# A change to a kernel

A Trainium2 kernel in raw Bass. Each change is traced through the code before it is run; then its result is given, and at the end why.

## The inputs

From the reference program:

~~~python
kernel_name = 'mk_gnn_resnorm_d4_gnn_r8_2e389d'
~~~

The reference program's inputs, by name, type and shape:

~~~text
x: float32 [12500, 32]
src: int32 [200000]
dst: int32 [200000]
edge_attr_10: float32 [200000, 10]
edge_attr_3: float32 [200000, 3]
edge_attr_5: float32 [200000, 5]
edge_weight: float32 [200000]
edge_weight1: float32 [200000, 1]
L0_gnn_W: float32 [6, 8, 8]
L1_gnn_lambda_max: float32 [1]
L1_gnn_cheb_W: float32 [96, 32]
L1_gnn_cheb_b: float32 [32]
L1_gnn_gat_W_src: float32 [32, 32]
L1_gnn_gat_b_src: float32 [32]
L1_gnn_gat_W_dst: float32 [32, 32]
L1_gnn_gat_b_dst: float32 [32]
L1_gnn_gat_attn: float32 [1, 32]
L2_gnn_W1: float32 [10, 16]
L2_gnn_W2: float32 [16, 896]
~~~

## The kernel

This version passes the check below. Parts that the changes do not touch are left out, as marked.

~~~python
from contextlib import ExitStack
import math
import concourse.bass as bass
from concourse import mybir
F32 = mybir.dt.float32
F16 = mybir.dt.float16
BF16 = mybir.dt.bfloat16
I32 = mybir.dt.int32
U8 = mybir.dt.uint8
F8 = mybir.dt.float8e3
ALU = mybir.AluOpType
ACT = mybir.ActivationFunctionType
AX = mybir.AxisListType
P = 128
D = 32
M = 8
LOG_P = 7
EPS = 1e-5
BIG = 1e30
DEEP = -200.0
GRP = 56
SUB = 28
CAP = 32
HL, HR = 2 * GRP, GRP
RC = 12
RUN = 7
CELL_ONE = 4.0
def shapes(n_nodes, n_edges):
    nj = -(-n_nodes // P)
    t = -(-(-(-n_edges // P)) // 784) * 784
    return nj, t
def chain(engine, sem, start):
    count = [0]
    def link(instruction):
        count[0] += 1
        instruction.then_inc(sem, 1)
        engine.wait_ge(sem, start + count[0])
    return link, count
def gnn_kernel(nc, x, src, dst, emb_t, attr3, attr5, edge_w, edge_w1, l0_w, lam, cheb_w, cheb_b,
               gat_ws, gat_bs, gat_wd, gat_bd, gat_attn, w1, w2, out):
    NJ = x.shape[1]
    T = src.shape[1]
    ROWS = P * NJ
    EP = P * T
    C_SUM = 98
    C_MSG = 56
    assert T % (2 * C_SUM) == 0 and T % (2 * C_MSG) == 0
    JB = 14
    BLOCKS = NJ // JB
    assert NJ % JB == 0 and JB * (D + 1) <= 512
    BT = T // GRP
    assert BT * GRP == T and GRP % SUB == 0 and SUB < CAP < GRP < 2 * CAP
    NS = T // SUB
    CHUNKS = BT + NJ
    ROUNDS = [list(range(c, min(c + RC, CHUNKS))) for c in range(0, CHUNKS, RC)]
    CELLS = CHUNKS * P * ROWS
    SPARE = -(-CELLS // 2 ** 18) * 2 ** 18
    assert EP <= 2 ** 18
    LAST_W = len(ROUNDS[-1])
    LAST_C = ROUNDS[-1][0]
    assert NJ % RUN == 0 and all((c * 171) >> 11 == c // RC for c in range(CHUNKS))
    SLOTS = 4
    TX = HL + T + HR
# ... lines 64 to 70 stand in the diff
    top = ExitStack()
    with top:
        def keep(name, shape, dt=F32):
            return top.enter_context(nc.sbuf_tensor(name, shape, dt))
        level = {}
        def signal(name):
            sem = top.enter_context(nc.semaphore(name))
            level[id(sem)] = 0
            return sem
        def at(sem, count):
            return level[id(sem)] + count
        def close(sem, count):
            level[id(sem)] += count
        src_rows = nc.dram_tensor("src_rows", [P, T], I32).ap()
        table_l0 = nc.dram_tensor("table_l0", [ROWS, 112], F32).ap()
        table = nc.dram_tensor("table", [ROWS, D], F32).ap()
        table_fd = nc.dram_tensor("table_fd", [ROWS, D], F32).ap()
        scanned_rows = nc.dram_tensor("scanned_rows", [EP, D], F32).ap()
        gat_rows = nc.dram_tensor("gat_rows", [EP, D + 2], F32).ap()
        start_rows = nc.dram_tensor("start_rows", [EP, D], F32).ap()
        hidden = nc.dram_tensor("hidden", [P, T, 16], F32).ap()
        unit = nc.dram_tensor("unit", [P, T // C_MSG, 3, C_MSG], F32).ap()
        adj = nc.dram_tensor("adj", [SPARE + EP, 1], U8).ap()
        adj_flat = adj.rearrange("n a -> (n a)")
        ov_rows = nc.dram_tensor("ov_rows", [ROWS, D], F32).ap()
        over_rows = nc.dram_tensor("over_rows", [P * BT, D], F32).ap()
        cell_rows = nc.dram_tensor("cell_rows", [EP], I32).ap()
        worth_rows = nc.dram_tensor("worth_rows", [EP], U8).ap()
        dense_rows = nc.dram_tensor("dense_rows", [ROWS, D], F32).ap()
        x_cur = keep("x_cur", [P, NJ, D])
        same = keep("same", [P, T])
        end_i = keep("end_i", [P, NJ], I32)
        start_i = keep("start_i", [P, NJ], I32)
        nonempty = keep("nonempty", [P, NJ])
        dinv = keep("dinv", [P, NJ])
        cross_lo = keep("cross_lo", [P, P])
        cross_hi = keep("cross_hi", [P, NJ])
        first_f = keep("first_f", [P, 1])
        last_f = keep("last_f", [P, 1])
        first_row = keep("first_row", [P, 1], I32)
        ident = keep("ident", [P, P])
        ones = keep("ones", [P, P])
        iota_f = keep("iota_f", [P, P])
        eps = keep("eps", [P, 1])
        tail = keep("tail", [P, D + 1])
        fill = keep("fill", [P, D])
        lam_c = keep("lam_c", [P, 6])
        agg = keep("agg", [P, NJ * (D + 1)])
        spread = keep("spread", [P, NJ * (D + 1)])
        stat = keep("stat", [P, NJ, 4])
        sq = keep("sq", [P, NJ, D])
        osame = keep("osame", [P, NS])
# ... lines 123 to 128 stand in the diff
        w_terms = keep("w_terms", [P, 3 * 16 * M], F16)
        w_vec = keep("w_vec", [P, 16 * M], BF16)
        w_unit = keep("w_unit", [P, 2])
        ident_h = keep("ident_h", [P, P], F16)
        ident_b = keep("ident_b", [P, P], BF16)
        key = spread[:, 0:TX].bitcast(I32)
        own_cell = sq[:].rearrange("p j f -> p (j f)")[:, 0:T].bitcast(I32)
        spare = sq[:].rearrange("p j f -> p (j f)")[:, T:2 * T].bitcast(I32)
        repeat = agg[:, 0:T // 2].bitcast(BF16)
        later = agg[:, T // 2:T].bitcast(BF16)
        equal = agg[:, T:T + (T + GRP) // 2].bitcast(BF16)
        s_in = signal("s_in")
        s_v = signal("s_v")
        s_pool = signal("s_pool")
        s_pe = signal("s_pe")
        s_act = signal("s_act")
        s_vdone = signal("s_vdone")
        s_write = signal("s_write")
        agg_blank = signal("agg_blank")
        s_agg = signal("s_agg")
        adj_zero = signal("adj_zero")
        keys_made = signal("keys_made")
# ... lines 151 to 157 stand in the diff
        s_tp = signal("s_tp")
        s_xt = signal("s_xt")
        s_mm = signal("s_mm")
        s_ev = signal("s_ev")
        free = [signal(f"free{b}") for b in range(2)]
        cells_in = [signal(f"cells_in{b}") for b in range(SLOTS)]
        cells_used = signal("cells_used")
        split = signal("split")
        evicted = signal("evicted")
        crossed_made = signal("crossed_made")
        crossed_free = signal("crossed_free")
        over_put = signal("over_put")
        over_turned = signal("over_turned")
        over_summed = signal("over_summed")
        rows_out = signal("rows_out")
        sums_blank = signal("sums_blank")
        extra_in = signal("extra_in")
        over_out = signal("over_out")
        over_back = signal("over_back")
        loaded = [signal(f"loaded{b}") for b in range(2)]
        stored = [signal(f"stored{b}") for b in range(2)]
        def gather_signals(tag):
            return [signal(f"gathered_{tag}{b}") for b in range(2)]
        def row_gather(pool, dest, table_ap, index):
            return pool.indirect_dma_start(out=dest, out_offset=None, in_=table_ap,
                                           in_offset=bass.IndirectOffsetOnAxis(ap=index, axis=0))
        def scans(v, buf, mask, carry, n):
            for f in range(n):
                last = v.tensor_tensor_scan(buf[:, :, f], mask, buf[:, :, f], carry[:, f:f + 1],
                                            ALU.mult, ALU.add)
            return last
        def prepare(lo_f, hi_f, iota_b):
            with ExitStack() as st:
                def sb(name, shape, dt=F32):
                    return st.enter_context(nc.sbuf_tensor(name, shape, dt))
                dst_x = sb("dst_x", [P, TX], I32)
                src_x = sb("src_x", [P, TX], I32)
                dst_f = sb("dst_f", [P, TX])
                dst_lo = sb("dst_lo", [P, TX], I32)
                dst_hi = sb("dst_hi", [P, TX], I32)
                src_lo = sb("src_lo", [P, TX], I32)
                src_hi = sb("src_hi", [P, TX], I32)
                over_f = src_lo[:].bitcast(F32)
                place_t = sb("place_t", [P, TX], I32)
                place_p = sb("place_p", [P, TX], I32)
                chunk = sb("chunk", [P, TX], I32)
                turn = sb("turn", [P, TX], I32)
                step = src_hi[:].bitcast(F32)
                part_f = sb("part_f", [P, TX])
                iota_i = sb("iota_i", [P, P], I32)
                prev_i = sb("prev_i", [P, 1], I32)
                next_i = sb("next_i", [P, 1], I32)
                pn = sb("pn", [P, 4])
                oc = sb("oc", [P, 4])
                orow = sb("orow", [P, NS])
                wb = sb("wb_l0", [P, 4 * 112])
                l0_rows = sb("l0_rows", [P, NJ, 112])
                xt = [sb(f"xt{b}", [P, P]) for b in range(2)]
                pt = [st.enter_context(nc.psum_tensor(f"pt{b}", [P, 512], F32)) for b in range(2)]
                po = [st.enter_context(nc.psum_tensor(f"po{b}", [P, 512], F32)) for b in range(2)]
                R3 = 1.0 / math.sqrt(3.0)
                R6 = 1.0 / math.sqrt(6.0)
                x_in = signal("x_in")
                w_zero = signal("w_zero")
                w_in = signal("w_in")
                w_scaled = signal("w_scaled")
                w_copied = signal("w_copied")
                PIECES = 5
                mid = slice(HL, HL + T)
                heads = slice(HL, HL + T, SUB)
                with nc.Block() as block:
                    @block.gpsimd
                    def _(pool):
                        nc.gpsimd.memset(dst_x[:], ROWS - 1).then_inc(s_pool, 1)
                        nc.gpsimd.memset(src_x[:], ROWS - 1).then_inc(s_pool, 1)
                        nc.gpsimd.memset(prev_i[:], -1).then_inc(s_pool, 1)
                        nc.gpsimd.memset(next_i[:], -1).then_inc(s_pool, 1)
                        nc.gpsimd.iota(iota_i[:], [[1, P]], base=0, channel_multiplier=0).then_inc(s_pool, 1)
                        nc.gpsimd.memset(ones[:], 1.0).then_inc(s_pool, 1)
                        nc.gpsimd.memset(eps[:], EPS).then_inc(s_pool, 1)
                        nc.gpsimd.iota(place_t[:].rearrange("p (t g) -> p t g", g=GRP), [[1, TX // GRP], [0, GRP]],
                                       base=-(HL // GRP), channel_multiplier=BT).then_inc(s_pool, 1)
                        pool.wait_ge(s_pool, 8)
                        nc.gpsimd.affine_select(out=ident[:], in_=ones[:], compare_op=ALU.is_equal, fill=0.0,
                                                base=0, pattern=[[-1, P]], channel_multiplier=1).then_inc(s_pool, 1)
# ... lines 243 to 303 left out
                    def _(v):
# ... lines 305 to 348 left out
                        e = slice(HL - GRP, TX)
                        V.tensor_tensor(over_f[:, e], dst_f[:, e], dst_f[:, HL - 2 * GRP:TX - GRP], ALU.is_equal)
                        link(V.scalar_tensor_tensor(part_f[:, e], place_t[:, e], -float(BT), dst_hi[:, e], ALU.add, ALU.subtract))
                        link(V.tensor_tensor(part_f[:, e], part_f[:, e], over_f[:, e], ALU.mult))
                        link(V.scalar_tensor_tensor(chunk[:, e], dst_hi[:, e], float(BT), part_f[:, e], ALU.add, ALU.add))
# ... lines 354 to 474 left out
        OV_R = (BT - 1) // RC
# ... lines 476 to 480 left out
        DYN0 = RC * (OV_R + 2) - 1 - BT
# ... lines 482 to 491 left out
        def dense_pass(tag, number, table_sb, back, cells, finish, more=False, normed=None, scatters=None):
            LOAD0 = number * PASS_LOADS
            OV_END = BT - OV_R * RC
            ORDER = AS_READY if scatters else PLAIN
            BACK = N_R if scatters else OV_R + 4
# ... lines 497 to 500 left out
            with ExitStack() as st:
                def sb(name, shape, dt=F32):
                    return st.enter_context(nc.sbuf_tensor(f"{name}_{tag}", shape, dt))
                parts = sb("parts", [P, NJ, D, 3], BF16)
                over = sb("over", [P, BT, D])
                sums = sb("sums", [P, NS, D])
                block_heads = sums[:].rearrange("p (t a) f -> p t a f", a=GRP // SUB)[:, :, 0, :]
                acc = [st.enter_context(nc.psum_tensor(f"acc_{tag}{b}", [P, RC // HELD, 512], F32)) for b in range(2)]
                crossed = [st.enter_context(nc.psum_tensor(f"crossed_{tag}{b}", [P, 512], F32)) for b in range(2)]
                summed = agg[:, 0:NJ * D].rearrange("p (j f) -> p j f", f=D)
                complete = [max(ORDER.index((BT + j) // RC) for j in range(k * JB, (k + 1) * JB)) for k in range(BLOCKS)]
                with nc.Block() as block:
                    @block.sync
                    def _(sp):
                        if scatters:
                            chunks = {0: RC, OV_R: BT, N_R - 1: BT}
                            for r in range(1, OV_R):
                                chunks[r] = RC * (r + 1)
                            for k, r in enumerate(by_node):
                                chunks[r] = sp.value_load(need_i[0:1, k:k + 1], min_val=1, max_val=BT)
                            for i, r in enumerate(ORDER):
                                sp.wait_ge(scattered, chunks[r])
                                for g in range(SLICES):
                                    cell_load(sp, cells, LOAD0 + i * SLICES + g, ORDER)
                        else:
                            for n in range(SLOTS, PASS_LOADS):
                                cell_load(sp, cells, LOAD0 + n)
                        if more:
                            for n in range(PASS_LOADS, PASS_LOADS + SLOTS):
                                cell_load(sp, cells, LOAD0 + n)
                        if normed:
                            write_blocks(sp, out, x_cur, 2, 2)
                    @block.tensor
                    def _(pe):
                        def cross(k):
                            pe.wait_ge(over_summed, at(over_summed, 2))
                            if k >= 2:
                                pe.wait_ge(crossed_free, at(crossed_free, k - 1))
                            nc.tensor.matmul(crossed[k % 2][:, 0:JB * D], ocross_lo[:], spread[:, k * JB * D:(k + 1) * JB * D],
                                             start=True, stop=True).then_inc(crossed_made, 1)
                        for t, r in enumerate(ORDER):
                            m = len(ROUNDS[r])
                            if t >= 2:
                                pe.wait_ge(evicted, at(evicted, t - 1))
                            for g in range(SLICES):
                                n = LOAD0 + t * SLICES + g
                                pe.wait_ge(cells_in[n % SLOTS], 16 * (n // SLOTS + 1))
                                if t == 0 and g % 2 == 0:
                                    pe.wait_ge(split, at(split, g // 2 + 1))
                                for i in range(RUN):
                                    j = g * RUN + i
                                    moving = parts[:, j, :, :].rearrange("p f t -> p (f t)")
                                    for c in range(m):
                                        h = c % HELD
                                        last = nc.tensor.matmul(acc[t % 2][:, c // HELD, h * 3 * D:(h + 1) * 3 * D],
                                                                cells[n % SLOTS][:, (i * m + c) * P:(i * m + c + 1) * P], moving,
                                                                start=(j == 0 and h == 0), stop=(j == NJ - 1 and (h == HELD - 1 or c == m - 1)))
                                last.then_inc(cells_used, 1)
                                if t == BACK and 2 <= g < 2 + BLOCKS:
                                    cross(g - 2)
                        if BACK == N_R:
                            for k in range(BLOCKS):
                                cross(k)
                    @block.scalar
                    def _(act):
                        act.dma_start(dense_rows.rearrange("(p j) f -> p j f", p=P), table_sb[:]).then_inc(rows_out, 16)
                        act.wait_ge(evicted, at(evicted, ORDER.index(OV_R) + 1))
                        with nc.allow_non_contiguous_dma(reason="sums of blocks, in rows"):
                            act.dma_start(over_rows.rearrange("(c p) f -> p c f", p=P), over[:]).then_inc(over_put, 16)
                        act.wait_ge(over_put, at(over_put, 16))
                        act.dma_start(over[:], over_rows.rearrange("(p t) f -> p t f", p=P)).then_inc(over_turned, 16)
                        act.wait_ge(over_out, at(over_out, 16 * NS))
                        act.dma_start(back[:], ov_rows.rearrange("(p j) f -> p j f", p=P)).then_inc(over_back, 16)
                        if normed:
                            for k in range(BLOCKS):
                                norm_root(act, block_of(k), at(s_vdone, 1 + 2 * k))
                    @block.gpsimd
                    def _(pool):
                        if scatters:
                            cell, worth = scatters
                            scatter_cells(pool, cell, worth, NEXT, T)
# ... lines 582 to 595 stand in the diff
                                                    oob_is_err=False).then_inc(over_out, 16)
                    @block.vector
                    def _(v):
                        V = nc.vector
                        link, count = chain(v, s_v, at(s_v, 0))
                        V.memset(sums[:], 0.0).then_inc(sums_blank, 1)
                        for k in range(BLOCKS):
                            js = block_of(k)
                            x, rest = table_sb[:, js, :], summed[:, js, :]
                            link(V.tensor_scalar(parts[:, js, :, 0], x, CELL_ONE, None, ALU.mult))
                            link(V.scalar_tensor_tensor(rest, x, CELL_ONE, parts[:, js, :, 0], ALU.mult, ALU.subtract))
                            link(V.tensor_copy(parts[:, js, :, 1], rest))
                            link(V.tensor_tensor(rest, rest, parts[:, js, :, 1], ALU.subtract))
                            V.tensor_copy(parts[:, js, :, 2], rest).then_inc(split, 1)
                        v.wait_ge(split, at(split, BLOCKS))
                        def parts_added(dest, i, lo, hi):
                            whole = (hi - lo) // HELD
                            for b, k, m in ((lo // HELD, whole, HELD), (hi // HELD, 1, hi % HELD)):
                                if k * m:
                                    first = b * HELD - lo
                                    last = V.tensor_reduce(
                                        dest[:, first:first + k * m, :].rearrange("p (b c) f -> p b (c f)", c=m),
                                        acc[i % 2][:, b:b + k, 0:m * 3 * D].rearrange("p b (g t) -> p b g t", t=3), AX.X, ALU.add)
                            return last
                        for step, n in STEPS:
                            if step == "cross":
                                v.wait_ge(crossed_made, at(crossed_made, n + 1))
                                if n == 0:
                                    v.wait_ge(over_back, at(over_back, 16))
                                V.tensor_tensor(back[:, block_of(n), :], back[:, block_of(n), :],
                                                crossed[n % 2][:, 0:JB * D].rearrange("p (j f) -> p j f", f=D), ALU.add).then_inc(crossed_free, 1)
                                v.wait_ge(crossed_free, at(crossed_free, n + 1))
                                if complete[n] < BACK:
                                    finish(v, link, n)
                                continue
                            v.wait_ge(cells_used, LOAD0 + SLICES * (n + 1))
                            r = ORDER[n]
                            c0, m = ROUNDS[r][0], len(ROUNDS[r])
                            if r < OV_R:
                                parts_added(over[:, c0:c0 + m, :], n, 0, m).then_inc(evicted, 1)
                            elif r > OV_R:
                                parts_added(summed[:, c0 - BT:c0 - BT + m, :], n, 0, m).then_inc(evicted, 1)
                            else:
                                parts_added(over[:, c0:BT, :], n, 0, OV_END)
                                parts_added(summed[:, 0:RC - OV_END, :], n, OV_END, m).then_inc(evicted, 1)
                                v.wait_ge(extra_in, at(extra_in, 16 * NS))
                                link(V.tensor_tensor(sums[:], sums[:], by_col(extra[:]), ALU.mult))
                                v.wait_ge(over_turned, at(over_turned, 16))
                                link(V.tensor_tensor(block_heads, block_heads, over[:], ALU.add))
                                for f in range(D):
                                    last = V.tensor_tensor_scan(sums[:, :, f], osame[:], sums[:, :, f], 0.0, ALU.mult, ALU.add)
                                last.then_inc(over_summed, 1)
                                v.wait_ge(over_summed, at(over_summed, 1))
                                V.tensor_tensor(spread[:, 0:NJ * D].rearrange("p (j f) -> p j f", f=D),
                                                ocross_hi[:].rearrange("p (j a) -> p j a", a=1).to_broadcast([P, NJ, D]),
                                                sums[:, NS - 1:NS, :].to_broadcast([P, NJ, D]), ALU.mult).then_inc(over_summed, 1)
                            if n == BACK - 1:
                                v.wait_ge(evicted, at(evicted, n + 1))
                                v.wait_ge(rows_out, at(rows_out, 16))
                            for k in range(BLOCKS):
                                if complete[k] == n >= BACK:
                                    v.wait_ge(evicted, at(evicted, n + 1))
                                    finish(v, link, k)
                        close(s_v, count[0])
                if normed:
                    close(s_vdone, 2 * BLOCKS)
                    close(s_act, BLOCKS)
                    close(s_write, 16 * BLOCKS)
                for sem, count in ((split, BLOCKS), (evicted, N_R), (crossed_made, BLOCKS),
# ... lines 665 to 690 stand in the diff
        def l0_pass(lo_f, hi_f, cell, worth):
            CH = C_MSG
            SUBS = 4
            HOTS = 2
            CS = CH // SUBS
            STACK = 8
            TILES = CH // STACK
            HALVES = ((0, 4), (4, 3))
            assert CS * SUBS == CH and STACK * TILES == CH and STACK * 10 <= P and sum(n for _, n in HALVES) == TILES
            gathered = gather_signals("l0")
            A = 1.0 / math.sqrt(10.0)
            B = 1.0 / math.sqrt(30.0)
            with ExitStack() as st:
                def sb(name, shape, dt=F32):
                    return st.enter_context(nc.sbuf_tensor(name, shape, dt))
                own_worth = sb("own_worth", [P, T], F8)
                idx = [sb(f"idx_l0{b}", [P, CH], I32) for b in range(2)]
                rows = [sb(f"g_l0{b}", [P, CH, 112]) for b in range(2)]
                a3 = [sb(f"a3_{b}", [P, CH, 3]) for b in range(2)]
                a5 = [sb(f"a5_{b}", [P, CH, 5]) for b in range(2)]
                s0 = [sb(f"s0_{b}", [P, CH]) for b in range(2)]
                scalar_sum = sb("scalar_sum", [P, CH, M])
                def term(flat):
                    return flat.rearrange("p (t o k) -> p t o k", o=M, k=3)
                terms = [term(sb(f"term{k}", [P, CH * 24])[:]) for k in range(2)]
                zf = sb("zf_l0", [P, D, CH])
                mask = sb("mask_l0", [P, D, CH])
                same0 = sb("same0_l0", [P, 1])
                msg = sb("msg_l0", [P, CH, D])
                ends_y = stat[:].rearrange("p j f -> p (j f)")[:, 24:24 + 2 * CH].rearrange("p (t a) -> p t a", a=2)
                squares = sb("squares", [P, CH, 3])
                length = sb("length", [P, CH])
                direction = [sb(f"direction{b}", [P, 3, CH]) for b in range(2)]
                lower = sb("lower", [P, P])
                zeros = sb("zeros", [P, CH * D])
                zero_b = sb("zero_b", [P, P], BF16)
                lo1 = [sb(f"lo1_{b}", [P, CS, P], BF16) for b in range(HOTS)]
                hi1 = [sb(f"hi1_{b}", [P, CS, NJ], BF16) for b in range(HOTS)]
                cnt = sb("cnt", [P, NJ])
                cum = sb("cum", [P, 4, NJ])
                marks = sb("marks", [P, BT - 1])
                passed = sb("passed", [P, len(ROUNDS), BT - 1])
                wd = sb("wd", [STACK * 10, STACK * 16])
                emb_s = [sb(f"emb_s{b}", [STACK * 10, TILES * P]) for b in range(2)]
                hid = sb("hid", [P, CH, 16])
                acc = st.enter_context(nc.psum_tensor("acc_l0", [P, 4 * 512], F32))
                p_h = st.enter_context(nc.psum_tensor("p_h", [P, 512], F32))
                p_bm = st.enter_context(nc.psum_tensor("p_bm", [P, 512], F32))
                p_cnt = st.enter_context(nc.psum_tensor("p_cnt", [P, 512], F32))
                p_sv = st.enter_context(nc.psum_tensor("p_sv", [P, 512], F32))
                p_cum = p_cnt[:, 128:128 + 2 * NJ].rearrange("p (a n) -> p a n", a=2)
                acc_edge = acc[:, 0:CH * D].rearrange("p (t f) -> p t f", f=D)
                bm = p_bm[:, 0:9 * CH].rearrange("p (t n) -> p t n", n=9)
                s_p = p_sv[:, 0:CH]
                v_p = p_sv[:, CH:4 * CH].rearrange("p (t k) -> p t k", k=3)
                iota_p = p_sv[:, 4 * CH:4 * CH + P]
                one_hot = signal("one_hot")
                counted = signal("counted")
                h_in = [signal(f"h_in{b}") for b in range(2)]
                h_made = signal("h_made")
                h_free = signal("h_free")
                h_out = signal("h_out")
                zero_out = signal("zero_out")
                w1_in = signal("w1_in")
                len_made = signal("len_made")
                len_root = signal("len_root")
                unit_out = [signal(f"unit_out{b}") for b in range(2)]
                row_used = signal("row_used_l0")
                prep_made = signal("prep_made")
                prep_free = signal("prep_free")
                acc_made = signal("acc_made")
                turned_l0 = signal("turned_l0")
                mask_l0 = signal("mask_l0")
                summed_l0 = signal("summed_l0")
                msg_out = signal("msg_out")
                z = scanned_rows.rearrange("(p t) f -> p t f", p=P)
                zero_dest = start_rows.rearrange("(p t) f -> p (t f)", p=P)
                LINKS = 32
                n = T // CH // 2
                n_chunks = T // CH
# ... lines 771 to 775 left out
                assert GRP == 2 * n_chunks
# ... lines 777 to 782 left out
                src_i = part(T).bitcast(I32).rearrange("p (h s) -> p h s", s=SUB)
# ... lines 784 to 804 left out
                def count_shift(link, k):
                    w = T + GRP
                    link(nc.vector.tensor_tensor(equal[:, 0:w], key[:, HL - GRP:HL + T].bitcast(F32),
                                                 key[:, bass.ds(HL - GRP + k, w)].bitcast(F32), ALU.is_equal))
                    nc.vector.tensor_tensor(later, later, equal[:, GRP:w], ALU.add)
                    return nc.vector.tensor_tensor(repeat, repeat, equal[:, bass.ds(GRP - k, T)], ALU.add)
                with nc.Block() as block:
                    @block.sync
                    def _(sp):
# ... lines 814 to 841 left out
                        with nc.allow_non_contiguous_dma(reason="cells by edges, in runs of 56"):
                            sp.dma_start(cell[:].rearrange("p (c t) -> p c t", t=GRP),
                                         cell_rows.rearrange("(c p t) -> p c t", p=P, t=GRP)).then_inc(cells_turned, 16)
                            sp.dma_start(worth[:].bitcast(U8).rearrange("p (c t) -> p c t", t=GRP),
                                         worth_rows.rearrange("(c p t) -> p c t", p=P, t=GRP)).then_inc(cells_turned, 16)
# ... lines 847 to 857 left out
                    def _(pool):
# ... lines 859 to 861 left out
                        nc.gpsimd.iota(spare, [[1, T]], base=0, channel_multiplier=T)
                        nc.gpsimd.affine_select(out=lower[:], in_=ones[:], compare_op=ALU.is_ge, fill=0.0,
                                                base=0, pattern=[[1, P]], channel_multiplier=-1).then_inc(s_pool, 1)
# ... lines 865 to 873 left out
                    def _(v):
# ... lines 875 to 994 left out
                        link(V.tensor_scalar(marks[:], iota_f[:, 1:BT], float(P * GRP), None, ALU.mult))
                        link(V.tensor_tensor(passed[:, 0:N_DYN, :],
                                             cum[:, 2, DYN0:DYN0 + RC * (N_DYN - 1) + 1:RC].rearrange("p (r a) -> p r a", a=1).to_broadcast([P, N_DYN, BT - 1]),
                                             marks[:].rearrange("p (a c) -> p a c", a=1).to_broadcast([P, N_DYN, BT - 1]), ALU.is_gt))
# ... lines 999 to 1030 left out
                        link(V.tensor_scalar(col(16).bitcast(I32), col(15).bitcast(I32), 0x7F800000, None, ALU.bitwise_and))
                        link(V.tensor_scalar(col(17).bitcast(I32), col(16).bitcast(I32), -1.0, 2130706432.0, ALU.mult, ALU.add))
# ... lines 1033 to 1157 left out
        def residual_norm_stage(tag, cells, number, scale_table=False, weights=None, scatters=None):
            with ExitStack() as st:
                banks = [st.enter_context(nc.psum_tensor(f"pc_{tag}{b}", [P, 512], F32)) for b in range(2)]
                with nc.Block() as block:
                    @block.gpsimd
                    def _(pool):
                        fetch_sums(pool, agg[:, 0:NJ * D].rearrange("p (j f) -> p j f", f=D), scanned_rows)
                        if scatters:
                            cell, worth = scatters
                            scatter_cells(pool, cell, worth, HEAD, NEXT)
                    @block.sync
                    def _(sp):
# ... lines 1170 to 1172 left out
                        if not scatters:
# ... lines 1174 to 1342 left out
        def gat_pass(m_last):
# ... lines 1344 to 1347 left out
            with ExitStack() as st:
                def sb(name, shape, dt=F32):
                    return st.enter_context(nc.sbuf_tensor(name, shape, dt))
                idx = [sb(f"idx_gat{b}", [P, CH], I32) for b in range(2)]
# ... lines 1352 to 1641 left out
        def l2_pass():
# ... lines 1643 to 1654 left out
            with ExitStack() as st:
# ... lines 1656 to 1659 left out
                idx = [sb(f"idx_l2{b}", [P, CH], I32) for b in range(2)]
# ... lines 1661 to 1741 left out
                with nc.Block() as block:
                    @block.sync
                    def _(sp):
# ... lines 1745 to 1774 left out
                        def phase(c, b, index=True, start=True):
                            other = 1 - b
                            next_hidden(c + 1, other)
                            if index:
# ... lines 1779 to 1804 left out
                        phase(NC - 3, 1, index=False)
                        phase(NC - 2, 0, index=False, start=False)
# ... lines 1807 to 2038 left out
                    def _(v):
# ... lines 2040 to 2137 left out
                        def one_chunk(c, b, times, first=False, second=False, more=True):
# ... lines 2139 to 2141 left out
                            for pr in range(PRS):
# ... lines 2143 to 2158 left out
                                if not first and pr in STEPS:
                                    message(c - 1, other, here - other, STEPS.index(pr), second)
# ... lines 2161 to 2180 left out
        with ExitStack() as edges:
            cell = edges.enter_context(nc.sbuf_tensor("cell", [P, T], I32))
            worth = edges.enter_context(nc.sbuf_tensor("worth", [P, T], F8))
# ... lines 2184 to 2189 left out
            with ExitStack() as st:
# ... lines 2191 to 2195 left out
                residual_norm_stage("l0", cells, 0, scale_table=True, weights=weights, scatters=(cell, worth))
                for r, x0 in enumerate((x_cur, h)):
                    dense_pass(f"cheb{r}a", 2 * r, sq, back, cells, step_finish(x0, x1, back), more=True,
                               scatters=None if r else (cell, worth))
# ... lines 2200 to 2211 left out
def kernel(**inputs):
# ... lines 2213 to 2217 left out
    NJ, T = shapes(n_nodes, n_edges)
# ... lines 2219 to 2247 left out
~~~

## The check

Each version is built for the chip and then run in the instruction-level simulator with its race detector on. The run must end, and the outputs must be finite and agree with the reference within bounds. A version can fail by a data race, a semaphore race, a deadlock, NaN or inf, wrong values, a read of memory that it has not written, or a refusal by the build. The simulator fills memory that was never written with NaN and refuses most reads of bytes that still belong to an earlier tile.

## Change 1, to the kernel above

~~~diff
--- before.py
+++ after.py
@@ -64,7 +64,6 @@
     assert TX % GRP == 0 and P * BT <= 32 * P and C_MSG == GRP
     HEAD, NEXT, PAUSE = 6 * GRP, 6 * GRP + 24, (BT - 8) * GRP
     PACED = [*range(HEAD // GRP), *range(PAUSE // GRP, BT)]
-    UNPACED = [c for c in range(BT) if c not in PACED]
     PAIR = 2
     assert GRP % 2 == 0 and C_MSG % (2 * PAIR) == 0
     GROUPS = [(4 * g, min(4, NJ - 4 * g)) for g in range(-(-NJ // 4))]
@@ -123,6 +122,7 @@
         orow_i = keep("orow_i", [P, NS], I32)
         need_i = keep("need_i", [P, len(ROUNDS)], I32)
         extra = keep("extra", [P, NS])
+        spacer = keep("spacer", [P, P], I32)
         extra_i = keep("extra_i", [P, NS], I32)
         ocross_lo = keep("ocross_lo", [P, P])
         ocross_hi = keep("ocross_hi", [P, NJ])
@@ -151,7 +151,7 @@
         cells_put = signal("cells_put")
         cells_turned = signal("cells_turned")
         adj_out = [signal(f"adj_out{b}") for b in range(2)]
-        paced_out = [signal(f"paced_out{k}") for k in range(2)]
+        spaced = signal("spaced")
         scattered = signal("scattered")
         fetched = [signal(f"fetched{k}") for k in range(BLOCKS)]
         s_scatter = signal("s_scatter")
@@ -582,14 +582,14 @@
                         pool.wait_ge(rows_out, at(rows_out, 16))
                         pool.wait_ge(sums_blank, at(sums_blank, 1))
                         for t in range(NS):
-                            if t and t % 4 == 0 and not scatters:
+                            if t and t % 2 == 0 and not scatters:
                                 pool.wait_ge(cells_used, LOAD0 + t // 2)
                             pool.indirect_dma_start(out=sums[:, t, :], out_offset=None, in_=dense_rows,
                                                     in_offset=bass.IndirectOffsetOnAxis(ap=extra_i[:, t:t + 1], axis=0),
                                                     bounds_check=ROWS - 1, oob_is_err=False).then_inc(extra_in, 16)
                         pool.wait_ge(over_summed, at(over_summed, 1))
                         for t in range(NS):
-                            if t and t % 4 == 0 and not scatters:
+                            if t and t % 2 == 0 and not scatters:
                                 pool.wait_ge(cells_used, LOAD0 + (OV_R + 1) * SLICES + t // 2)
                             pool.indirect_dma_start(out=ov_rows, out_offset=bass.IndirectOffsetOnAxis(ap=orow_i[:, t:t + 1], axis=0),
                                                     in_=sums[:, t, :], in_offset=None, bounds_check=ROWS - 1,
@@ -665,26 +665,20 @@
                                    (crossed_free, BLOCKS), (over_put, 16), (over_turned, 16), (over_summed, 2), (over_out, 16 * NS), (over_back, 16), (rows_out, 16), (sums_blank, 1), (extra_in, 16 * NS)):
                     close(sem, count)
         def chunk_landed(pool, c):
-            if c in PACED:
-                for k in range(2):
-                    pool.wait_ge(paced_out[k], 8 * GRP * (PACED.index(c) + 1))
-            else:
-                u = UNPACED.index(c)
-                pool.wait_ge(adj_out[u % 2], 16 * GRP * (u // 2 + 1))
+            pool.wait_ge(adj_out[c % 2], 16 * GRP * (c // 2 + 1))
             pool.sem_inc(scattered, 1)
         def scatter_cells(pool, cell, worth, first, last):
             for t in range(first, last):
                 c = t // GRP
+                done = adj_out[c % 2]
                 if c in PACED:
                     n = PACED.index(c) * GRP + t % GRP
-                    done = paced_out[n % 2]
-                    if n >= 2:
-                        pool.wait_ge(done, 16 * (n // 2))
-                else:
-                    done = adj_out[UNPACED.index(c) % 2]
+                    if n:
+                        pool.wait_ge(spaced, n)
+                    nc.gpsimd.iota(spacer[:], [[0, P]], base=0, channel_multiplier=0).then_inc(spaced, 1)
                 pool.indirect_dma_start(out=adj, out_offset=bass.IndirectOffsetOnAxis(ap=cell[:, t:t + 1], axis=0),
                                         in_=worth[:, t:t + 1].bitcast(U8), in_offset=None).then_inc(done, 16)
-                if c and t % GRP == (2 if c in PACED and c - 1 in PACED else GRP - 1):
+                if c and t % GRP == GRP - 1:
                     chunk_landed(pool, c - 1)
             if last == T:
                 chunk_landed(pool, BT - 1)
~~~

### Trace

1. The diff, hunk by hunk.
 - `UNPACED` is deleted.
 - `spacer`, [P, P] I32, is kept for the whole kernel: 512 bytes per partition.
 - The two semaphores `paced_out` become the single semaphore `spaced`.
 - In `dense_pass`, both pool loops now wait on `cells_used` every second column instead of every fourth.
 - `chunk_landed` waits on `adj_out[c % 2]` for every chunk.
 - `scatter_cells` chooses `done = adj_out[c % 2]`. In paced chunks it issues an `iota` into `spacer`, preceded by a wait on `spaced`. The landing is reported at the last column of the next chunk only.

2. Sizes. `EP <= 2 ** 18` and `T` a multiple of 784 leave T = 784 or 1568. For T = 1568, BT = 28 and NS = 56. `spare` slices `sq` up to 2T = 3136 = 32·98, so NJ is at least 98. With NJ = 98, SLICES is taken as NJ / RUN = 14, which agrees with `for i in range(RUN)` and j reaching NJ - 1. OV_R = 27 // 12 = 2, CHUNKS = 126, and there are 11 rounds. HEAD = 336, NEXT = 360, PAUSE = 20·56. PACED is chunks 0-5 and 20-27.

3. Can the wait in `chunk_landed` be met by the wrong increments? Column t adds 16 to `adj_out[c % 2]`.
 - First trip: chunk 0 puts 56·16 = 896 on semaphore 0. Chunk 1 goes to semaphore 1. At t = 111 the pool waits `adj_out[0] >= 896`, and chunk 2 has not been issued, so 896 is everything ever issued there.
 - Middle: t = 391 is the last column of chunk 6. It waits for chunk 5, `adj_out[1] >= 896*3`, with chunks 1, 3 and 5 issued and 7 not yet.
 - Last: t = 1567 waits for chunk 26 at 896·14, then `if last == T` waits for chunk 27 on semaphore 1 at 896·14.
 The Trainium skill's DMA page warns that DMAs sharing a semaphore can fill each other's count. Here each threshold equals the total issued, so it means all data has landed. No looser reading of the count is possible.

4. Does the split into calls disturb this? The residual stage runs `HEAD..NEXT`, which is columns 0-23 of chunk 6, with no landing in either version. The dense pass resumes at column 24 of chunk 6. The call for 0..HEAD is not printed. If it covers those columns, it ends at t = 335, column 55 of chunk 5, having reported chunk 4. The old code reported chunk 4 at column 2 of chunk 5. The total on `scattered` at each call's end is unchanged, and the final total is 28.

5. Does a reader of `adj` gain or lose an order? SP waits `scattered >= chunks[r]`, for example 12 for round 0. The twelfth increment follows the full wait for chunk 11, with all earlier ones before it. `pool.sem_inc(scattered, 1)` still stands after the wait in pool program order. The increments now come later for paced chunks, but every one is still given. The pool waits inside `scatter_cells` only on its own DMAs and its own iotas, so SP waiting longer cannot close a cycle.

6. Which waits were removed? The old paced branch waited for the DMA two columns back. Did that order two writes of one cell? Columns 0 and 1 were already in flight together, and chunks 6-19 already ran with up to two chunks outstanding. That alone does not close the question: paced columns are now mutually unordered too. The offsets come from `cell`, where repeats are to be sent to the area above `SPARE` (`adj` has `SPARE + EP` rows). The `spare` iota starts at partition·T and steps by 1, which gives each edge its own row. The lines that blend `own_cell` and `spare` are left out, but the old pacing never ordered adjacent columns, nor more than alternate ones within a parity, so distinct cells are what keeps these writes apart.

7. Lifetime of `cell` and `worth`, the sources of the scatters: the waits for chunks 26 and 27 cover every DMA on both parities, because each is the full total of its semaphore. Both tiles are therefore free of reads before the pool goes on.

8. Is the `spacer` write ordered with itself? The GPSIMD page warns that Pool instructions are no barrier between cores.
 - n = 0 has no wait and no earlier writer.
 - n = 1 waits `spaced >= 1`, and only iota 0 has been issued.
 - n = 335 waits 335.
 - At t = 1120, PACED.index(20) = 6 and n = 336, with exactly 336 iotas behind it, across blocks as well.
 - The last is n = 783.
 All increments come from one engine, and each threshold is the exact total. Nobody reads `spacer`, so NaN fill does not matter. `spaced` is never rebased by `close`, and its waits are absolute.

9. Is the `iota` legal? Pattern `[[0, P]]` has 128 elements, matching a row of `spacer`. The output is int32 in SBUF. The kernel already uses a zero step in `[0, GRP]` for `place_t`. Nothing touches PSUM.

10. Can the denser wait on `cells_used` in the extra gathers hang? The last threshold is at t = 54: LOAD0 + 27. VectorE needs `extra_in` in round OV_R = 2, after it has incremented `evicted` for that round. PE at t = 4 waits `evicted >= 3`, which is already given, so PE can reach LOAD0 + 5·14 = 70 without the extras. 27 lies below 70. The cell loads on SP do not wait for the pool.

11. The second loop: the thresholds run from LOAD0 + 42 + 1 to LOAD0 + 42 + 27 = LOAD0 + 69. `over_back` is needed at cross 0, whose matmul comes at t = BACK = 6, g = 2, after 84 or more slices. `over_summed` has been incremented before, so VectorE goes on evicting for PE. `STEPS` is not printed, but its cross step waits for a matmul issued after that point. 69 is reached first, and there is no cycle. With `scatters`, neither wait exists.

12. Removed names: the printed lines no longer use `paced_out` or `UNPACED`. Uses in lines left out cannot be seen.

13. Space: `spacer` adds 512 bytes under every stage. `prepare` is large: twelve [P, 1736] tiles are 83328 bytes and `l0_rows` is 43904. With its smaller tiles it comes to about 131 KB, over about 66 KB of visible kept tiles and 7840 for `cell` and `worth`, if those are live then. That is about 206 KB against about 208 KiB, before `lo_f`, `hi_f`, `iota_b` and anything else hidden. The total cannot be formed, since their types and nesting are left out. This is the one open risk.

14. Weighing: the semaphore thresholds are exact totals, the new waits are reachable, and the landing reports keep their order. The riskiest new access is the unpaced write of `adj` in chunks 0-5 and 20-27, closed for readers by `pool.wait_ge(adj_out[c % 2], 16 * GRP * (c // 2 + 1))` before `sem_inc(scattered, 1)`. The remaining doubt is a build refusal for space through the 512 bytes. The forecast is a pass.

Verdict before the run: it passes the check (chance of passing: 83 in 100).

### Result

The version passed the check. It also gave the right result on a Trainium2 chip.

## Why change 1 passed

A near version failed with a data race:

~~~text
RaceCondition: Single-core race (core 0)
WRITE(spacer) without proper synchronization with prior op WRITE(spacer) which is Pool instruction #1589, but this WRITE is only synchronized with Pool instructions through #20.
Prior Instruction I-5452 :  PL Iota wait:S[cells_turned]>=32 out=[dt.int32@spacer_set:[[16, 128], [1, 16]]] pattern=[[0, 16]] base=0 channel_multiplier=0 
Current Instruction I-5456 :  PL Iota out=[dt.int32@spacer_set:[[16, 128], [1, 16]]] pattern=[[0, 16]] base=0 channel_multiplier=0 
~~~

From that version to this one:

~~~diff
--- before.py
+++ after.py
@@ -123,5 +123,5 @@
         need_i = keep("need_i", [P, len(ROUNDS)], I32)
         extra = keep("extra", [P, NS])
-        spacer = keep("spacer", [P, 16], I32)
+        spacer = keep("spacer", [P, P], I32)
         extra_i = keep("extra_i", [P, NS], I32)
         ocross_lo = keep("ocross_lo", [P, P])
@@ -152,4 +152,5 @@
         cells_turned = signal("cells_turned")
         adj_out = [signal(f"adj_out{b}") for b in range(2)]
+        spaced = signal("spaced")
         scattered = signal("scattered")
         fetched = [signal(f"fetched{k}") for k in range(BLOCKS)]
@@ -672,5 +673,8 @@
                 done = adj_out[c % 2]
                 if c in PACED:
-                    nc.gpsimd.iota(spacer[:], [[0, 16]], base=0, channel_multiplier=0)
+                    n = PACED.index(c) * GRP + t % GRP
+                    if n:
+                        pool.wait_ge(spaced, n)
+                    nc.gpsimd.iota(spacer[:], [[0, P]], base=0, channel_multiplier=0).then_inc(spaced, 1)
                 pool.indirect_dma_start(out=adj, out_offset=bass.IndirectOffsetOnAxis(ap=cell[:, t:t + 1], axis=0),
                                         in_=worth[:, t:t + 1].bitcast(U8), in_offset=None).then_inc(done, 16)
~~~

The easiest place to break is the write of `spacer` before each paced scatter. Two successive iotas write the same bytes, and the scatter between them neither reads `spacer` nor makes Pool wait.

The near version issued the iota with no increment and no wait. Its message names exactly that pair: I-5452, held only by `cells_turned`, and I-5456, with no wait at all, "only synchronized with Pool instructions through #20". So the first iota's write was unordered with the second's.

Here each iota ends in `.then_inc(spaced, 1)` and the next is preceded by `pool.wait_ge(spaced, n)`. As `n` counts the paced columns already issued, every wait asks for all earlier iotas. The wider pattern, `[[0, P]]`, is not what cures the race.

The deciding rule comes from the message: a Pool write over an earlier Pool write needs a wait or an explicit drain. The Trainium skill, in its GPSIMD reference, says consecutive Pool instructions are no barrier between Q7 cores, but its stated hazard is a read of what a different core wrote. These two writes use the same partitions, so the message asks for more than that page states.

For the readers of `adj`, the longer flights of scatters into it are kept right by `pool.wait_ge(adj_out[c % 2], 16 * GRP * (c // 2 + 1))` before `sem_inc(scattered, 1)`.

The trace in hindsight. Step 8 decided it: every wait on `spaced` equals the iotas issued so far, up to 783.

Step 6 is false at "nor more than alternate ones within a parity". Column n waited for column n-2 and n-1 had waited for n-3, so the old pacing left only neighbouring columns unordered.

Step 5 is false at "The increments now come later for paced chunks" as a general claim: chunks 5 and 27 are reported where they were before.

Steps 10 and 11 assumed `SLICES` and the plain order, and took `cell_load` on trust. Step 6 left the blending of `own_cell` and `spare` unseen. The result settles step 13's doubt about space and step 12's about removed names; it shows no hang on the denser `cells_used` waits.

To carry over. When a scratch write on Pool is added inside a loop as a spacer, check that each write is ordered after the one before by a wait (here on a semaphore whose threshold equals the writes already issued) or an explicit drain, even though nothing reads the scratch.
